# A change to a kernel

A Trainium2 kernel in raw Bass. Each change is traced through the code before it is run; then its result is given, and at the end why.

## The inputs

From the reference program:

~~~python
kernel_name = 'mk_flamingo_gated_d2_seqx_r8_cc55f9'
~~~

The reference program's inputs, by name, type and shape:

~~~text
x: float32 [16, 128, 128]
ctx_1024: float32 [16, 128, 128]
mask_BxS2_bf0: bool [16, 128]
g_xattn: float32 [2]
g_ffn: float32 [2]
L0_xattn_Wq: float32 [128, 128]
L0_xattn_bq: float32 [128]
L0_xattn_Wk: float32 [128, 128]
L0_xattn_bk: float32 [128]
L0_xattn_Wv: float32 [128, 128]
L0_xattn_bv: float32 [128]
L0_xattn_Wo: float32 [128, 128]
L0_xattn_bo: float32 [128]
L0_ffn_shared_up: float32 [1, 128, 512]
L0_ffn_shared_down: float32 [1, 512, 128]
L0_ffn_routed_up: float32 [8, 128, 512]
L0_ffn_routed_down: float32 [8, 512, 128]
L0_ffn_router_w: float32 [128, 8]
L1_xattn_Wq: float32 [128, 1024]
L1_xattn_Wk: float32 [128, 1024]
L1_xattn_Wv: float32 [128, 1024]
L1_xattn_Wo: float32 [1024, 128]
L1_xattn_bo: float32 [128]
L1_ffn_gate_w: float32 [8, 128]
L1_ffn_gate_b: float32 [8]
L1_ffn_w1: float32 [8, 512, 128]
L1_ffn_b1: float32 [8, 512]
L1_ffn_w2: float32 [8, 128, 512]
L1_ffn_b2: float32 [8, 128]
~~~

## The kernel

This version passes the check below. Parts that the changes do not touch are left out, as marked.

~~~python
from contextlib import ExitStack
import numpy as np
# ... lines 3 to 8 stand in the diff
ACT = mybir.ActivationFunctionType
AX = mybir.AxisListType.X
B, S, D = 16, 128, 128
HEADS = 16
DK = D // HEADS
DH = 64
INNER = HEADS * DH
F = 512
FC = F // 128
E = 8
G = 4
U = HEADS // G
PAIRS = B // 2
GROUPS = 4
GB = B // GROUPS
GT = GB * S
R = 8
ROW = D + 2
NTILES = [(uses * B * S + E * 127) // 128 for uses in (2, 1)]
EPS = 1e-5
FMAX = float(np.finfo(np.float32).max)
class Tools:
    def __init__(self, nc, ctx, tag, used):
        self.nc, self.ctx, self.tag, self.used = nc, ctx, tag, used
    def sb(self, name, shape, dt=F32):
        return self.ctx.enter_context(self.nc.sbuf_tensor(f"{self.tag}_{name}", shape, dt))
    def ps(self, name, shape, dt=F32):
        return self.ctx.enter_context(self.nc.psum_tensor(f"{self.tag}_{name}", shape, dt))
    def sem(self, name):
        self.used.append(self.nc.alloc_semaphore(f"{self.tag}_{name}"))
        return self.used[-1]
def wide(ap, n):
    return ap.unsqueeze(2).to_broadcast([ap.shape[0], ap.shape[1], n])
def rows(ap, m):
    return ap.unsqueeze(1).to_broadcast([ap.shape[0], m, ap.shape[1]])
def start_phase(nc, k, w):
    with ExitStack() as ctx:
# ... lines 46 to 51 left out
        def _(sp):
            sp.dma_start(k.x[:, :, :], w["xr"]).then_inc(x_loaded, 16)
            sp.dma_start(k.graw[:, 0:2], w["g_xattn"].partition_broadcast(128)).then_inc(loaded, 16)
            sp.dma_start(k.graw[:, 2:4], w["g_ffn"].partition_broadcast(128)).then_inc(loaded, 16)
            sp.dma_start(k.ident[:, :], w["ident"]).then_inc(loaded, 16)
            for layer, slots in enumerate(k.slots):
                sp.dma_start(slots.bitcast(I32), w[f"padding{layer}"]).then_inc(k.slots_set, 16)
        @block.scalar
        def _(act):
            act.wait_ge(loaded, 48)
            nc.scalar.activation(k.tg[:, :], k.graw[:, :], ACT.Tanh).then_inc(tanh_done, 1)
            act.wait_ge(tanh_done, 1)
        @block.vector
        def _(dve):
            nc.vector.memset(k.half[:, :], -0.5)
            dve.wait_ge(x_loaded, 16)
            with dve.Fori(0, B) as b:
                nc.vector.bn_stats(k.stats[:, b, :], k.x[:, b, :])
def norm_stats(nc, dve, k, own, ready):
    m0, m1 = k.stats[:, :, 1], k.stats[:, :, 4]
    v0, v1 = k.stats[:, :, 2], k.stats[:, :, 5]
    nc.vector.tensor_tensor(k.mean[:, :], m0, m1, ALU.add).then_inc(own, 1)
    nc.vector.tensor_tensor(k.diff[:, :], m0, m1, ALU.subtract).then_inc(own, 1)
    nc.vector.tensor_tensor(k.var[:, :], v0, v1, ALU.add).then_inc(own, 1)
    dve.wait_ge(own, 3)
    nc.vector.tensor_scalar(k.mean[:, :], k.mean[:, :], 0.5, None, ALU.mult).then_inc(own, 1)
    nc.vector.tensor_tensor(k.diff[:, :], k.diff[:, :], k.diff[:, :], ALU.mult).then_inc(own, 1)
    nc.vector.tensor_scalar(k.var[:, :], k.var[:, :], 1.0 / D, EPS, ALU.mult, ALU.add).then_inc(own, 1)
    dve.wait_ge(own, 6)
    nc.vector.scalar_tensor_tensor(out=k.var[:, :], in0=k.diff[:, :], scalar=0.25, in1=k.var[:, :],
                                   op0=ALU.mult, op1=ALU.add).then_inc(ready, 1)
def attention_phase(nc, k, w, layer):
    first = layer == 0
    scale = float(np.float32(1.0) / np.sqrt(np.float32(DK if first else DH)))
    earlier = list(k.used)
    OC = 1 if first else HEADS * DH // 128
    gate = 2 * 0 + layer
    with ExitStack() as ctx:
        t = Tools(nc, ctx, f"att{layer}", k.used)
        if first:
# ... lines 92 to 96 left out
            ones = t.sb("ones", [128, G, U, G, DK])
            bv = t.sb("bv", [128, S])
            oinv = [t.sb(f"oinv{i}", [128, S]) for i in range(2)]
        else:
            wo, bo, wv, wqk, causal, hidden = k.wo1, k.bo1, k.wv1, k.wqk, k.causal, k.hidden
        ctxT = [t.sb(f"ctxT{i}", [128, S]) for i in range(2)]
        xn = [t.sb(f"xn{i}", [128, D]) for i in range(2)]
        xnT = [t.sb(f"xnT{i}", [128, S]) for i in range(2)]
        if first:
            qT = [t.sb(f"qT{i}", [128, U, S]) for i in range(2)]
            kraw = [t.sb(f"kraw{i}", [128, S]) for i in range(2)]
            kT = [t.sb(f"kT{i}", [128, G, S]) for i in range(2)]
            v = [t.sb(f"v{i}", [128, G, U, G, DK]) for i in range(2)]
        else:
            qT = [t.sb(f"qT{i}", [128, HEADS, S]) for i in range(2)]
            v = [t.sb(f"v{i}", [128, INNER]) for i in range(2)]
            bias = [t.sb(f"bias{i}", [128, S]) for i in range(2)]
        oT = [t.sb(f"oT{i}", [128, OC, S]) for i in range(2)]
        probs = [t.sb(f"probs{i}", [128, G, S]) for i in range(2 * U)]
        top = [t.sb(f"top{i}", [128, G]) for i in range(2 * U)]
        total = [t.sb(f"total{i}", [128, G]) for i in range(2 * U)]
        inv = [t.sb(f"inv{i}", [128, G]) for i in range(2 * U)]
        pT = [t.sb(f"pT{i}", [128, G, S]) for i in range(2)]
        sc_ps = [t.ps(f"sc_ps{i}", [128, G, S]) for i in range(2)]
        t_ps = [t.ps(f"t_ps{i}", [128, G, S]) for i in range(2)]
# ... lines 122 to 127 left out
        norm_own = t.sem("norm_own")
# ... lines 129 to 132 left out
        xn_ready, xnT_made, xnT_ready = t.sem("xn_ready"), t.sem("xnT_made"), t.sem("xnT_ready")
        q_made, q_ready = t.sem("q_made"), t.sem("q_ready")
        v_made, v_ready = t.sem("v_made"), t.sem("v_ready")
        sc_made, top_ready, shifted = t.sem("sc_made"), t.sem("top_ready"), t.sem("shifted")
# ... lines 137 to 147 left out
        if not first:
            nc.clear_and_free_semaphores(earlier)
# ... lines 150 to 153 left out
        def batch(i, par, ahead=0):
# ... lines 155 to 182 left out
        def _(pe):
            def x_transpose(i, par, ahead):
                b, q = batch(i, par, ahead)
                pe.wait_ge(xn_ready, b + 1)
                if not (isinstance(b, int) and b == 0):
                    pe.wait_ge(q_ready, QE * b)
                nc.tensor.transpose(q_ps[:, 0, :], xn[q][:, :], k.ident[:, :]).then_inc(xnT_made, 1)
            def project_q(i, par, ahead, g):
# ... lines 191 to 197 left out
                for hh in range(G):
                    mm = nc.tensor.matmul(q_ps[:, hh, :], wqk[:, G * g + hh, :], xnT[q][:, :], start=True, stop=True)
                mm.then_inc(q_made, 1)
# ... lines 201 to 217 left out
            def scores(i, par, ahead, g):
# ... lines 219 to 225 left out
                if g >= 2 or not (isinstance(b, int) and b == 0):
                    pe.wait_ge(shifted if first else masked, U * b + g - 1)
# ... lines 228 to 231 left out
                for hh in range(G):
                    mm = nc.tensor.matmul(sc_ps[g % 2][:, hh, :], qT[q][:, G * g + hh, :], ctxT[q][:, :],
                                          start=True, stop=True)
                mm.then_inc(sc_made, 1)
            def turn_probs(i, par, g):
# ... lines 237 to 240 left out
                for hh in range(G):
                    mm = nc.tensor.transpose(t_ps[g % 2][:, hh, :], probs[U * q + g][:, hh, :], k.ident[:, :])
                mm.then_inc(pT_made, 1)
            def values(i, par, ahead, g):
# ... lines 245 to 247 left out
                if first:
# ... lines 249 to 252 left out
                    for hh in range(G):
                        mm = nc.tensor.matmul(o_ps[32 * g:32 * g + 32, 0, :],
                                              v[q][:, hh, g, :, :].rearrange("p a b -> p (a b)"),
                                              pT[g % 2][:, hh, :], start=(hh == 0), stop=(hh == G - 1))
                    for hh in range(G):
                        mm = nc.tensor.matmul(o_ps[32 * g:32 * g + 32, 1, :],
                                              ones[:, hh, g, :, :].rearrange("p a b -> p (a b)"),
                                              pT[g % 2][:, hh, :], start=(hh == 0), stop=(hh == G - 1))
                else:
                    if g or not (isinstance(b, int) and b == 0):
                        pe.wait_ge(o_ready, U * b + g)
                    for hh in range(G):
                        h = G * g + hh
                        r = 64 * (hh % 2)
                        mm = nc.tensor.matmul(o_ps[r:r + 64, hh // 2, :], v[q][:, DH * h:DH * h + DH],
                                              pT[g % 2][:, hh, :], start=True, stop=True)
                mm.then_inc(o_made, 1)
            def project_out(i, par, ahead):
# ... lines 271 to 276 left out
                for c in range(OC):
                    mm = nc.tensor.matmul(y_ps[:, 0, :], oT[q][:, c, :], wo[:, c, :], start=(c == 0), stop=(c == OC - 1))
                mm.then_inc(y_made, 1)
# ... lines 280 to 326 left out
            else:
                pe.wait_ge(k.wqk_ready, U)
                for par in range(2):
                    pe.wait_ge(xn_ready, par + 1)
                    nc.tensor.transpose(t_ps[par][:, 0, :], xn[par][:, :], k.ident[:, :]).then_inc(xnT_made, 1)
                def first_q(b, g):
# ... lines 333 to 337 left out
                    for hh in range(G):
                        mm = nc.tensor.matmul(spread[g][:, hh, :], wqk[:, G * g + hh, :], xnT[b][:, :], start=True, stop=True)
                    mm.then_inc(q_made, 1)
# ... lines 341 to 362 left out
        def _(act):
            def take_xnT(i, par, ahead, src=q_ps[:, 0, :]):
                b, q = batch(i, par, ahead)
                act.wait_ge(xnT_made, b + 1)
                if not (isinstance(i, int) and i == 0 and ahead == 0):
                    act.wait_ge(q_made, QE * (b - 1))
                nc.scalar.activation(xnT[q][:, :], src, ACT.Copy).then_inc(xnT_ready, 1)
# ... lines 370 to 375 left out
            def take_v(i, par, ahead, half, bank=kv_ps):
# ... lines 377 to 380 left out
                if first:
# ... lines 382 to 385 left out
                    nc.scalar.activation(out, src, ACT.Copy).then_inc(v_ready, 1)
                else:
                    nc.scalar.activation(v[q][:, half * 512:half * 512 + 512],
                                         bank[:, :, :].rearrange("p a b -> p (a b)"), ACT.Copy).then_inc(v_ready, 1)
            def take_q(i, par, ahead, g, bank=q_ps):
# ... lines 391 to 403 left out
                nc.scalar.activation(qT[q][:, G * g:G * g + G, :], bank[:, :, :], ACT.Copy).then_inc(q_ready, 1)
            def exponentials(i, par, ahead, g):
                b, q = batch(i, par, ahead)
                act.wait_ge(shifted, U * b + g + 1)
                p = probs[U * q + g][:, :, :]
                nc.scalar.activation(p, p, ACT.Exp, scale=scale).then_inc(exp_done, 1)
            def take_pT(i, par, g):
# ... lines 411 to 414 left out
                nc.scalar.activation(pT[g % 2][:, :, :], t_ps[g % 2][:, :, :], ACT.Copy).then_inc(pT_ready, 1)
# ... lines 416 to 465 left out
        def _(pool):
# ... lines 467 to 470 left out
            nc.gpsimd.tensor_tensor(k.rstd[:, :], k.var[:, :], k.half[:, :], ALU.pow).then_inc(rstd_ready, 1)
            pool.wait_ge(weights, 16 * NW)
            if first:
                pool.wait_ge(bo_full, 1)
                nc.gpsimd.memset(ones[:, :, :, :, :], 0.0).then_inc(base_own, 1)
                pool.wait_ge(base_own, 1)
                for hh in range(G):
                    nc.gpsimd.memset(ones[:, hh, :, hh, :], 1.0).then_inc(ones_set, 1)
            nc.gpsimd.tensor_scalar(bo[:, :], bo[:, :], k.tg[:, gate:gate + 1], None, ALU.mult).then_inc(base_own, 1)
            pool.wait_ge(base_own, 2 if first else 1)
            nc.gpsimd.tensor_tensor(k.base[:, :, :], k.x[:, :, :], rows(bo[:, :], B), ALU.add).then_inc(base_ready, 1)
            def mask_k(i, par, ahead):
# ... lines 483 to 486 left out
                nc.gpsimd.tensor_tensor(kT[q][:, :, :], rows(kraw[q][:, :], G), wide(headmask[:, :], S),
                                        ALU.mult).then_inc(k_ready, 1)
            def normalize(i, par, ahead, g):
# ... lines 490 to 492 left out
                nc.gpsimd.tensor_tensor(p, p, wide(inv[U * q + g][:, :], S), ALU.mult).then_inc(probs_ready, 1)
# ... lines 494 to 515 left out
        def _(dve):
            def norm(i, par, ahead):
                b, q = batch(i, par, ahead)
                if not (isinstance(i, int) and i == 0 and ahead == 0):
                    dve.wait_ge(xnT_made, b - 1)
                if isinstance(b, int):
                    mean, rstd, x = k.mean[:, b:b + 1], k.rstd[:, b:b + 1], k.x[:, b, :]
                else:
                    mean, rstd, x = k.mean[:, bass.ds(b, 1)], k.rstd[:, bass.ds(b, 1)], k.x[:, b, :]
                nc.vector.tensor_scalar(xn[q][:, :], x, mean, rstd, ALU.subtract, ALU.mult).then_inc(xn_ready, 1)
            def make_bias(i, par, ahead):
# ... lines 527 to 529 left out
                nc.vector.scalar_tensor_tensor(out=bias[q][:, :], in0=hidden[:, b, :], scalar=-FMAX,
                                               in1=causal[:, :], op0=ALU.mult, op1=ALU.min).then_inc(bias_ready, 1)
            def find_top(i, par, ahead, g):
# ... lines 533 to 538 left out
                if first:
                    nc.vector.tensor_reduce(top[U * q + g][:, :], sc_ps[g % 2][:, :, :], AX, ALU.max).then_inc(top_ready, 1)
                else:
                    dve.wait_ge(bias_ready, b + 1)
                    nc.vector.tensor_tensor(p, sc_ps[g % 2][:, :, :], rows(bias[q][:, :], G), ALU.add).then_inc(masked, 1)
                    dve.wait_ge(masked, n + 1)
                    nc.vector.tensor_reduce(top[U * q + g][:, :], p, AX, ALU.max).then_inc(top_ready, 1)
            def shift(i, par, ahead, g):
# ... lines 547 to 550 left out
                nc.vector.tensor_tensor(p, src, wide(top[U * q + g][:, :], S), ALU.subtract).then_inc(shifted, 1)
            def add_up(i, par, ahead, g):
                b, q = batch(i, par, ahead)
                dve.wait_ge(exp_done, U * b + g + 1)
                nc.vector.tensor_reduce(total[U * q + g][:, :], probs[U * q + g][:, :, :], AX, ALU.add).then_inc(total_ready, 1)
# ... lines 556 to 559 left out
            def take_o(i, par, ahead, g):
                b, q = batch(i, par, ahead)
                dve.wait_ge(o_made, U * b + g + 1)
                if not (isinstance(i, int) and i == 0 and par + ahead < 2):
                    dve.wait_ge(y_made, b - 1)
                if first:
                    nc.vector.reciprocal(oinv[q][:, :], o_ps[:, 1, :]).then_inc(oinv_ready, 1)
                    dve.wait_ge(oinv_ready, b + 1)
                    nc.vector.tensor_tensor(oT[q][:, 0, :], o_ps[:, 0, :], oinv[q][:, :], ALU.mult).then_inc(o_ready, 1)
                else:
                    nc.vector.tensor_copy(oT[q][:, 2 * g:2 * g + 2, :], o_ps[:, 0:2, :]).then_inc(o_ready, 1)
            def finish(i, par, ahead):
                b, q = batch(i, par, ahead)
                dve.wait_ge(y_made, b + 1)
                nc.vector.scalar_tensor_tensor(out=k.x[:, b, :], in0=y_ps[:, 0, :], scalar=k.tg[:, gate:gate + 1],
                                               in1=k.base[:, b, :], op0=ALU.mult, op1=ALU.add).then_inc(x_ready, 1)
# ... lines 576 to 579 left out
            def pair(i, is_first, is_last):
                for par in range(2):
                    has_before = not (is_first and par == 0)
                    has_next = not (is_last and par == 1)
                    for g in range(U):
                        if g == 0 and not is_last:
                            norm(i, par, 2)
# ... lines 587 to 594 left out
                        if has_next:
                            shift(i, par, 1, g)
# ... lines 597 to 616 left out
            norm_stats(nc, dve, k, norm_own, var_ready)
            if first:
# ... lines 619 to 622 left out
                nc.vector.tensor_scalar(bv[:, :], k.ident[:, :], 0.0, bqkv[:, 2:3], ALU.mult, ALU.add).then_inc(bv_ready, 1)
                dve.wait_ge(bv_made, 1)
                nc.vector.tensor_tensor(bo[:, :], y_ps[:, 0, :], bo[:, :], ALU.add).then_inc(bo_full, 1)
# ... lines 626 to 629 left out
            for par in range(2):
                norm(0, par, 0)
                if not first:
                    make_bias(0, par, 0)
            for g in range(U):
                find_top(0, 0, 0, g)
                shift(0, 0, 0, g)
# ... lines 637 to 641 left out
            with dve.Fori(1, PAIRS - 1) as i:
                pair(i, False, False)
            pair(PAIRS - 1, False, True)
            take_o(PAIRS, 0, -1, U - 1)
            finish(PAIRS, 0, -1)
            row_stats(PAIRS, 0, -1)
            dve.wait_ge(stats_ready, B)
def experts_phase(nc, k, w, layer):
    first = layer == 0
    gate = 2 + layer
    PICKS = 2 if first else 1
    NT = NTILES[layer]
    tg = k.tg[:, gate:gate + 1]
    slots_dram, out_dram = k.slots[layer], k.outs[layer]
    with ExitStack() as ctx:
        t = Tools(nc, ctx, f"ffn{layer}", k.used)
        router = t.sb("router", [128, E])
# ... lines 659 to 672 stand in the diff
        else:
            router_b = t.sb("router_b", [128, E])
# ... lines 675 to 685 stand in the diff
        tile_i = t.sb("tile_i", [128, NT], I32)
        xin = [t.sb(f"xin{i}", [128, ROW]) for i in range(R)]
        xt = [t.sb(f"xt{i}", [128, 128]) for i in range(2)]
        h = [t.sb(f"h{i}", [128, F]) for i in range(2)]
        hT = [t.sb(f"hT{i}", [128, FC, 128]) for i in range(2)]
        y = [t.sb(f"y{i}", [128, D]) for i in range(R)]
        z = t.sb("z", [128, PICKS, B, D])
# ... lines 693 to 712 stand in the diff
        xt_made, xt_ready, up_made, h_ready, turned, hT_ready, y_made, y_ready = (
            t.sem(n) for n in ("xt_made", "xt_ready", "up_made", "h_ready", "turned", "hT_ready", "y_made", "y_ready"))
        z_in = [t.sem(f"z_in{g}") for g in range(GROUPS)]
        z1_added, z_added, stats_ready, stored = t.sem("z1_added"), t.sem("z_added"), t.sem("stats_ready"), t.sem("stored")
        block = ctx.enter_context(nc.Block())
        NC = 7 if first else 8
        def all_tiles(step, engine):
            for r in range(R):
                step(r, 0, r, True)
            with engine.Fori(1, NT // R) as i:
                for r in range(R):
                    step(R * i + r, i, r, False)
            for r in range(NT % R):
                step(NT - NT % R + r, NT // R, r, False)
        def left(tile):
            return NT - 1 - tile if isinstance(tile, int) else 3
        @block.sync
        def _(sp):
# ... lines 731 to 737 stand in the diff
                sp.dma_start(dst, src).then_inc(consts, 16)
            if first:
                sp.dma_start(sup[:, :], w["shared_up"]).then_inc(shared_in, 16)
                sp.dma_start(sdown[:, :, :], w["shared_down"]).then_inc(shared_in, 16)
                for dst, src in [(wqT[:, :, :], w["wqT1"]), (wkT[:, :, :], w["wkT1"])]:
                    sp.dma_start(dst, src).then_inc(qk_in, 16)
                for dst, src in [(k.wv1[:, :], w["wv1"]), (k.wo1[:, :, :], w["wo1"]),
                                 (k.bo1[:, :], w["bo1"].partition_broadcast(128)), (k.causal[:, :], w["causal"]),
                                 (k.hidden[:, :, :], w["mask"].partition_broadcast(128))]:
                    sp.dma_start(dst, src).then_inc(k.att1_in, 16)
            sp.wait_ge(scattered, 16 * PICKS * B)
            def load(tile, i, r, is_first):
                if not is_first:
# ... lines 751 to 755 left out
            for g in range(GROUPS):
                for p in range(PICKS):
                    src = out_dram[p * B + GB * g:p * B + GB * g + GB].rearrange("b s d -> s b d")
                    sp.dma_start(z[:, p, GB * g:GB * g + GB, :], src).then_inc(z_in[g], 16)
            if not first:
                for g in range(GROUPS):
                    sp.wait_ge(z_added, g + 1)
                    sp.dma_start(w["out"][:, GB * g:GB * g + GB, :], k.x[:, GB * g:GB * g + GB, :]).then_inc(stored, 16)
# ... lines 764 to 784 stand in the diff
                    nc.tensor.matmul(sup_ps[c][:, :], sup[:, 128 * c:128 * c + 128],
                                     xT[:, GB * g:GB * g + GB, :].rearrange("p a b -> p (a b)"),
                                     start=True, stop=True).then_inc(sup_made, 1)
            def shared_down(g):
                pe.wait_ge(sh_ready, FC * (g + 1))
                if g >= 2:
                    pe.wait_ge(sdn_taken, g - 1)
                for s in range(GB):
                    for c in range(FC):
                        mm = nc.tensor.matmul(sdn_ps[g % 2][:, 128 * s:128 * s + 128], shT[g % 2][:, c, S * s:S * s + S],
                                              sdown[:, c, :], start=(c == 0), stop=(c == FC - 1))
# ... lines 796 to 804 stand in the diff
                shared_up(1)
                ranks()
                shared_down(0)
                pe.wait_ge(slots_ready, PICKS)
                for g in range(1, GROUPS):
                    if g + 1 < GROUPS:
# ... lines 811 to 813 left out
                for u in range(U):
                    for hh in range(G):
                        mm = nc.tensor.matmul(sup_ps[u][:, D * hh:D * hh + D], wqT[:, G * u + hh, :], wkT[:, G * u + hh, :],
                                              start=True, stop=True)
                    mm.then_inc(wqk_made, 1)
                pe.wait_ge(k.wqk_ready, U)
                pe.wait_ge(sdn_taken, GROUPS)
# ... lines 821 to 824 left out
            def turn_x(tile, i, r):
                pe.wait_ge(tile_in[r], 16 * (i + 1))
                if not (isinstance(tile, int) and tile == 0):
                    pe.wait_ge(xt_ready, tile)
                nc.tensor.transpose(tr_ps, xin[r][:, 0:D], k.ident[:, :]).then_inc(xt_made, 1)
            def expert_of(tile):
                at = tile_i[0:1, tile:tile + 1] if isinstance(tile, int) else tile_i[0:1, bass.ds(tile, 1)]
                return pe.value_load(at, min_val=0, max_val=E - 1)
            def up(tile, r):
                e = expert_of(tile)
                pe.wait_ge(xt_ready, tile + 1)
                if not (isinstance(tile, int) and tile < 2):
                    pe.wait_ge(h_ready, tile - 1)
                nc.tensor.matmul(up_ps[r % 2][:, :], xt[r % 2][:, :], k.wup[:, e, :], start=True, stop=True).then_inc(up_made, 1)
            def turn_h(tile, r):
                pe.wait_ge(h_ready, tile + 1)
                if not (isinstance(tile, int) and tile < 2):
                    pe.wait_ge(hT_ready, tile - 1)
                for c in range(FC):
                    mm = nc.tensor.transpose(turn_ps[r % 2][:, 128 * c:128 * c + 128], h[r % 2][:, 128 * c:128 * c + 128], k.ident[:, :])
                mm.then_inc(turned, 1)
            def down(tile, r):
                e = expert_of(tile)
                pe.wait_ge(hT_ready, tile + 1)
                if not (isinstance(tile, int) and tile < 2):
                    pe.wait_ge(y_ready, tile - 1)
                for c in range(FC):
                    mm = nc.tensor.matmul(y_ps[r % 2][:, 0:D], hT[r % 2][:, c, :], k.wdn[:, e, c, :], start=(c == 0), stop=(c == FC - 1))
                mm.then_inc(y_made, 1)
            def step(tile, i, r, is_first):
                if left(tile) >= 3:
                    turn_x(tile + 3, i + (r + 3) // R, (r + 3) % R)
                if left(tile) >= 2:
                    up(tile + 2, r + 2)
                if left(tile) >= 1:
                    turn_h(tile + 1, r + 1)
                down(tile, r)
            for r in range(3):
                turn_x(r, 0, r)
                if r < 2:
                    up(r, r)
            turn_h(0, 0)
# ... lines 867 to 886 stand in the diff
                        act.wait_ge(sdn_made, g - 1)
                    for c in range(FC):
                        act.wait_ge(sup_made, FC * g + c + 1)
                        nc.scalar.activation(shT[g % 2][:, c, :], sup_ps[c][:, :], ACT.Gelu).then_inc(sh_ready, 1)
                for u in range(U):
                    act.wait_ge(wqk_made, u + 1)
                    nc.scalar.activation(k.wqk[:, G * u:G * u + G, :].rearrange("p h d -> p (h d)"), sup_ps[u][:, :],
                                         ACT.Copy).then_inc(k.wqk_ready, 1)
            def take_x(tile, r):
                act.wait_ge(xt_made, tile + 1)
                if not (isinstance(tile, int) and tile < 2):
                    act.wait_ge(up_made, tile - 1)
                nc.scalar.activation(xt[r % 2][:, :], tr_ps, ACT.Copy).then_inc(xt_ready, 1)
            def hidden(tile, r):
                act.wait_ge(turned, tile + 1)
                if not (isinstance(tile, int) and tile < 2):
# ... lines 903 to 905 left out
            def step(tile, i, r, is_first):
                if left(tile) >= 3:
                    take_x(tile + 3, r + 3)
                if left(tile) >= 1:
                    hidden(tile + 1, r + 1)
            for r in range(3):
                take_x(r, r)
            hidden(0, 0)
            all_tiles(step, act)
        @block.gpsimd
        def _(pool):
            pool.wait_ge(var_ready, 1)
            nc.gpsimd.tensor_tensor(k.rstd[:, :], k.var[:, :], k.half[:, :], ALU.pow).then_inc(rstd_ready, 1)
# ... lines 919 to 935 stand in the diff
            def put(tile, i, r, is_first):
                pool.wait_ge(y_ready, tile + 1)
                pool.wait_ge(tile_in[r], 16 * (i + 1))
                pool.sem_inc(puts_begun, 1)
                nc.gpsimd.indirect_dma_start(out_dram.rearrange("b s d -> (b s) d"),
                                             bass.IndirectOffsetOnAxis(xin[r][:, D:D + 1].bitcast(I32), 0),
                                             y[r][:, :], None).then_inc(tile_out[r], 16)
            all_tiles(put, pool)
        @block.vector
        def _(dve):
# ... lines 946 to 982 stand in the diff
            step(V.tensor_tensor(pr[:, :, :], pr[:, :, :], wide(total[:, :], E), ALU.mult))
            def pick(prob, m, idx, onehot):
                step(V.tensor_reduce(m[:, :], prob, AX, ALU.max))
                step(V.tensor_tensor(tmp[:, :, :], prob, wide(m[:, :], E), ALU.is_lt))
                step(V.scalar_tensor_tensor(out=tmp[:, :, :], in0=tmp[:, :, :], scalar=float(E), in1=it, op0=ALU.mult, op1=ALU.add))
                step(V.tensor_reduce(idx[:, :], tmp[:, :, :], AX, ALU.min))
                step(V.tensor_tensor(onehot, it, wide(idx[:, :], E), ALU.is_equal))
            pick(pr[:, :, :], m1, i1, o1[:, :, :])
            step(V.scalar_tensor_tensor(out=o2[:, :, :], in0=o1[:, :, :], scalar=-2.0, in1=pr[:, :, :], op0=ALU.mult, op1=ALU.add))
            pick(o2[:, :, :], m2, i2, o2[:, :, :])
# ... lines 993 to 999 stand in the diff
                step(V.tensor_tensor(i2[:, :], i2[:, :], top[:, :], ALU.mult))
# ... lines 1001 to 1047 stand in the diff
                    V.scalar_tensor_tensor(out=xg, in0=sdn_ps[g % 2][:, :].rearrange("p (b d) -> p b d", d=D), scalar=tg,
                                           in1=xg, op0=ALU.mult, op1=ALU.add).then_inc(sdn_taken, 1)
            else:
                dve.wait_ge(plan_ready, 1)
                dve.wait_ge(k.bias_in, 32)
            def expert_of(tile):
                at = tile_i[0:1, tile:tile + 1] if isinstance(tile, int) else tile_i[0:1, bass.ds(tile, 1)]
                return dve.value_load(at, min_val=0, max_val=E - 1)
            def take_h(tile, r):
# ... lines 1057 to 1059 left out
                if not (isinstance(tile, int) and tile < 2):
# ... lines 1061 to 1063 left out
                else:
                    V.tensor_tensor(h[r % 2][:, :], up_ps[r % 2][:, :], k.b1[:, e, :], ALU.add).then_inc(h_ready, 1)
            def take_y(tile, i, r, is_first):
# ... lines 1067 to 1069 left out
                if not is_first:
                    dve.wait_ge(tile_out[r], 16 * i)
                if first:
                    dve.wait_ge(tile_in[r], 16 * (i + 1))
                    V.tensor_scalar(y[r][:, :], y_ps[r % 2][:, 0:D], xin[r][:, D + 1:D + 2], None, ALU.mult).then_inc(y_ready, 1)
                else:
                    V.tensor_tensor(y[r][:, :], y_ps[r % 2][:, 0:D], k.b2[:, e, :], ALU.add).then_inc(y_ready, 1)
            def tile_step(tile, i, r, is_first):
                if left(tile) >= 2:
                    take_h(tile + 2, r + 2)
                take_y(tile, i, r, is_first)
# ... lines 1081 to 1083 left out
            if first:
                dve.wait_ge(sdn_taken, GROUPS)
            for g in range(GROUPS):
                dve.wait_ge(z_in[g], 16 * PICKS)
                xg = k.x[:, GB * g:GB * g + GB, :]
                if first:
                    V.tensor_tensor(xg, z[:, 0, GB * g:GB * g + GB, :], xg, ALU.add).then_inc(z1_added, 1)
                    dve.wait_ge(z1_added, g + 1)
                    V.tensor_tensor(xg, z[:, 1, GB * g:GB * g + GB, :], xg, ALU.add).then_inc(z_added, 1)
                    dve.wait_ge(z_added, g + 1)
                    for b in range(GB * g, GB * g + GB):
                        V.bn_stats(k.stats[:, b, :], k.x[:, b, :]).then_inc(stats_ready, 1)
                else:
                    V.scalar_tensor_tensor(out=xg, in0=z[:, 0, GB * g:GB * g + GB, :], scalar=tg, in1=xg,
                                           op0=ALU.mult, op1=ALU.add).then_inc(z_added, 1)
class Kept:
    pass
def flamingo(nc, w):
    with ExitStack() as ctx:
# ... lines 1103 to 1107 left out
        k.ident = t.sb("ident", [128, 128])
        k.graw = t.sb("graw", [128, 4])
        k.tg = t.sb("tg", [128, 4])
        k.half = t.sb("half", [128, B])
        k.stats = t.sb("stats", [128, B, 6])
        k.mean, k.diff, k.var, k.rstd = (t.sb(n, [128, B]) for n in ("mean", "diff", "var", "rstd"))
# ... lines 1114 to 1116 left out
        k.causal = t.sb("causal", [128, S])
        k.hidden = t.sb("hidden", [128, B, S], U8)
        k.att1_in, k.wqk_ready = t.sem("att1_in"), t.sem("wqk_ready")
        k.wup = t.sb("wup", [128, E, F])
        k.wdn = t.sb("wdn", [128, E, FC, D])
        k.b1, k.b2 = t.sb("b1", [128, E, F]), t.sb("b2", [128, E, D])
# ... lines 1123 to 1125 left out
        k.outs = [nc.dram_tensor(f"outs{i}", ((2 - i) * B + NTILES[i], S, D), F32, kind="Internal").ap() for i in range(2)]
# ... lines 1127 to 1131 left out
def kernel(x, ctx_1024, mask_BxS2_bf0, g_xattn, g_ffn, L0_xattn_Wq, L0_xattn_bq, L0_xattn_Wk, L0_xattn_bk,
# ... lines 1133 to 1137 left out
    def a(v):
        return np.asarray(v)
    head = np.arange(128) // DK % G
    padding = [np.zeros((n, 128, ROW), np.int32) for n in NTILES]
    for layer in range(2):
        padding[layer][:, :, D] = (2 - layer) * B * S + np.arange(128 * NTILES[layer]).reshape(-1, 128)
    data = {
# ... lines 1145 to 1148 left out
        "ident": np.eye(128, dtype=np.float32),
        "headmask": (head[:, None] == np.arange(G)[None]).astype(np.float32),
        "causal": np.where(np.arange(S)[None] > np.arange(S)[:, None], np.float32(-FMAX), np.float32(0)),
        "iota": np.arange(E, dtype=np.float32),
        "wq0": a(L0_xattn_Wq).T, "wk0": a(L0_xattn_Wk).T, "wv0": a(L0_xattn_Wv).T,
        "bqkv0": np.stack([a(L0_xattn_bq), a(L0_xattn_bk), a(L0_xattn_bv)], 1),
# ... lines 1155 to 1161 left out
        "shared_down": a(L0_ffn_shared_down)[0].reshape(FC, 128, D).transpose(1, 0, 2),
        "up0": a(L0_ffn_routed_up).transpose(1, 0, 2),
        "down0": a(L0_ffn_routed_down).reshape(E, FC, 128, D).transpose(2, 0, 1, 3),
        "up1": a(L1_ffn_w1).transpose(2, 0, 1),
        "down1": a(L1_ffn_w2).transpose(0, 2, 1).reshape(E, FC, 128, D).transpose(2, 0, 1, 3),
        "b1": a(L1_ffn_b1), "b2": a(L1_ffn_b2),
# ... lines 1168 to 1174 stand in the diff
    nc = bacc.Bacc("TRN2", target_bir_lowering=False, num_devices=1)
    arrays, w = {}, {}
    for name, v in data.items():
        v = np.ascontiguousarray(v)
        arrays[f"in_{name}"] = v
        w[name] = nc.dram_tensor(f"in_{name}", v.shape, mybir.dt.from_np(v.dtype), kind="ExternalInput").ap()
    w["out"] = nc.dram_tensor("out", (S, B, D), F32, kind="ExternalOutput").ap()
    flamingo(nc, w)
    r = run_bass_kernel_spmd(nc, [arrays], core_ids=[0])
    return np.ascontiguousarray(r.results[0]["out"].transpose(1, 0, 2))
~~~

## The check

Each version is built for the chip and then run in the instruction-level simulator with its race detector on. The run must end, and the outputs must be finite and agree with the reference within bounds. A version can fail by a data race, a semaphore race, a deadlock, NaN or inf, wrong values, a read of memory that it has not written, or a refusal by the build. The simulator fills memory that was never written with NaN and refuses most reads of bytes that still belong to an earlier tile.

## Change 1, to the kernel above

~~~diff
--- before.py
+++ after.py
@@ -3,6 +3,7 @@
 import concourse.bass as bass
 from concourse import mybir
 F32 = mybir.dt.float32
+BF16 = mybir.dt.bfloat16
 U8 = mybir.dt.uint8
 I32 = mybir.dt.int32
 ALU = mybir.AluOpType
@@ -659,14 +660,13 @@
         iota = t.sb("iota", [128, E])
         iota_tile = t.sb("iota_tile", [128, NT])
         edges = t.sb("edges", [128, B])
+        earlier = t.sb("earlier", [128, E, E])
         before = t.sb("before", [128, 128])
-        ones = t.sb("ones", [128, 128])
+        before16, ones16 = t.sb("before16", [128, 128], BF16), t.sb("ones16", [128, 128], BF16)
         ids = t.sb("ids", [128, PICKS, B], I32)
         rowbuf = [t.sb(f"rowbuf{p}", [128, B, ROW]) for p in range(PICKS)]
-        xn = [t.sb(f"xn{i}", [128, D]) for i in range(2)]
-        xrT = [t.sb(f"xrT{i}", [128, S]) for i in range(2)]
+        xT = t.sb("xT", [128, B, S])
         if first:
-            xT = t.sb("xT", [128, B, S])
             sup, sdown = t.sb("sup", [128, F]), t.sb("sdown", [128, FC, D])
             shT = [t.sb(f"shT{i}", [128, FC, GT]) for i in range(2)]
             wqT, wkT = t.sb("wqT", [DH, HEADS, D]), t.sb("wkT", [DH, HEADS, D])
@@ -675,11 +675,9 @@
             weight = t.sb("weight", [128, B])
         pr, o1, o2, tmp = (t.sb(n, [128, B, E]) for n in ("pr", "o1", "o2", "tmp"))
         top, total, m1, i1, m2, i2 = (t.sb(n, [128, B]) for n in ("top", "total", "m1", "i1", "m2", "i2"))
-        uses = t.sb("uses", [128, B, E])
-        count = t.sb("count", [128, E, B])
-        upto = [t.sb(f"upto{i}", [128, E, B]) for i in range(2)]
-        tiles = t.sb("tiles", [128, E])
-        tupto = [t.sb(f"tupto{i}", [128, E]) for i in range(2)]
+        uses = t.sb("uses", [128, B, E], BF16)
+        tiles, uses_of, starts, ends = (t.sb(n, [128, E]) for n in ("tiles", "uses_of", "starts", "ends"))
+        tiles_before = t.sb("tiles_before", [128, E, E])
         slot = [t.sb(f"slot{p}", [128, B], I32) for p in range(PICKS)]
         at = t.sb("at", [128, NT, E])
         tile_e = t.sb("tile_e", [128, NT])
@@ -693,20 +691,22 @@
         bank = [t.ps(f"bank{i}", [128, 512]) for i in range(8)]
         tr_ps = bank[6][:, 0:128]
         lg_ps = bank[7][:, 0:B * E].rearrange("p (b e) -> p b e", e=E)
-        rank_ps = bank[5][:, 0:B * E]
-        count_ps = bank[5][:, 128:128 + B * E]
+        first_tr_ps = [bank[6], bank[4]]
+        rank_ps, count_ps = bank[5][:, 0:B * E], bank[6][:, 0:B * E]
         sup_ps, sdn_ps = bank[0:4], bank[4:6]
         up_ps, turn_ps, y_ps = bank[0:2], bank[2:4], bank[4:6]
         consts, shared_in = t.sem("consts"), t.sem("shared_in")
         norm_own, var_ready, rstd_ready = t.sem("norm_own"), t.sem("var_ready"), t.sem("rstd_ready")
-        xn_ready, xnT_made, xr_ready = t.sem("xn_ready"), t.sem("xnT_made"), t.sem("xr_ready")
+        xnT_made, xT_ready = t.sem("xnT_made"), t.sem("xT_ready")
+        counts16_ready, counted, copied, gates_ready = (t.sem(n) for n in ("counts16_ready", "counted", "copied", "gates_ready"))
         rows_ready, lg_made, shifted, e_ready, own = (t.sem(n) for n in ("rows_ready", "lg_made", "shifted", "e_ready", "own"))
         uses_ready, rank_made, slots_ready, ids_set, scattered, plan_ready = (
             t.sem(n) for n in ("uses_ready", "rank_made", "slots_ready", "ids_set", "scattered", "plan_ready"))
+        if not first:
+            weight_ready, weighted = t.sem("weight_ready"), t.sem("weighted")
         if first:
             qk_in, wqk_made = t.sem("qk_in"), t.sem("wqk_made")
-            xT_ready, sup_made, sh_ready, sdn_made, sdn_taken = (
-                t.sem(n) for n in ("xT_ready", "sup_made", "sh_ready", "sdn_made", "sdn_taken"))
+            sup_made, sh_ready, sdn_made, sdn_taken = (t.sem(n) for n in ("sup_made", "sh_ready", "sdn_made", "sdn_taken"))
         tile_in = [t.sem(f"tile_in{i}") for i in range(R)]
         puts_begun = t.sem("puts_begun")
         tile_out = [t.sem(f"tile_out{i}") for i in range(R)]
@@ -731,7 +731,7 @@
             loads = [(router[:, :], w[f"router{layer}"]), (iota[:, :], w["iota"].partition_broadcast(128)),
                      (iota_tile[:, :], w["iota_tile"][0:NT].partition_broadcast(128)),
                      (edges[:, :], w["edges"].partition_broadcast(128)), (before[:, :], w["before"]),
-                     (ones[:, :], w["ones"]), (ids[:, :, :], w["ids"][:, 0:PICKS, :])]
+                     (earlier[:, :, :], w["earlier"].partition_broadcast(128)), (ids[:, :, :], w["ids"][:, 0:PICKS, :])]
             if not first:
                 loads += [(router_b[:, :], w["router_b1"].partition_broadcast(128))]
             for dst, src in loads:
@@ -764,21 +764,27 @@
                 sp.wait_ge(stored, 16 * GROUPS)
         @block.tensor
         def _(pe):
-            def turn_pair(i, is_first):
-                for par in range(2):
-                    b = 2 * i + par
-                    pe.wait_ge(xn_ready, b + 1)
-                    if not (is_first and par == 0):
-                        pe.wait_ge(xr_ready, b)
-                    nc.tensor.transpose(tr_ps, xn[par][:, :], k.ident[:, :]).then_inc(xnT_made, 1)
-                    pe.wait_ge(xr_ready, b + 1)
-                    nc.tensor.matmul(lg_ps[:, b, :], xrT[par][:, :], router[:, :], start=True, stop=True).then_inc(lg_made, 1)
+            def turn_group(g):
+                if g >= 2:
+                    pe.wait_ge(xT_ready, g - 1)
+                for s in range(GB):
+                    b = GB * g + s
+                    pe.wait_ge(rows_ready, b + 1)
+                    mm = nc.tensor.transpose(first_tr_ps[g % 2][:, S * s:S * s + S], rowbuf[0][:, b, 0:D], k.ident[:, :])
+                mm.then_inc(xnT_made, 1)
+            def logits(g):
+                pe.wait_ge(xT_ready, g + 1)
+                for b in range(GB * g, GB * g + GB):
+                    mm = nc.tensor.matmul(lg_ps[:, b, :], xT[:, b, :], router[:, :], start=True, stop=True)
+                mm.then_inc(lg_made, 1)
             pe.wait_ge(consts, 16 * NC)
-            turn_pair(0, True)
-            with pe.Fori(1, PAIRS) as i:
-                turn_pair(i, False)
+            turn_group(0)
+            for g in range(GROUPS):
+                if g + 1 < GROUPS:
+                    turn_group(g + 1)
+                logits(g)
             def shared_up(g):
-                pe.wait_ge(xT_ready, GB * (g + 1))
+                pe.wait_ge(xT_ready, g + 1)
                 for c in range(FC):
                     if g:
                         pe.wait_ge(sh_ready, FC * (g - 1) + c + 1)
@@ -796,9 +802,13 @@
                 mm.then_inc(sdn_made, 1)
             def ranks():
                 pe.wait_ge(uses_ready, 1)
+                pe.wait_ge(counts16_ready, 2)
                 u = uses[:, :, :].rearrange("p b e -> p (b e)")
-                nc.tensor.matmul(rank_ps, before[:, :], u, start=True, stop=True)
-                nc.tensor.matmul(count_ps, ones[:, :], u, start=True, stop=True).then_inc(rank_made, 1)
+                nc.tensor.matmul(count_ps, ones16[:, :], u, start=True, stop=True).then_inc(counted, 1)
+                nc.tensor.matmul(rank_ps, before16[:, :], u, start=True, stop=False)
+                for back in range(1, B):
+                    mm = nc.tensor.matmul(rank_ps[:, back * E:], ones16[:, :], u[:, 0:(B - back) * E], start=False, stop=(back == B - 1))
+                mm.then_inc(rank_made, 1)
             if first:
                 pe.wait_ge(shared_in, 32)
                 shared_up(0)
@@ -867,20 +877,20 @@
             all_tiles(step, pe)
         @block.scalar
         def _(act):
-            def take(b, par, is_first):
-                act.wait_ge(xnT_made, b + 1)
-                if not is_first:
-                    act.wait_ge(lg_made, b - 1)
-                    if first:
-                        act.wait_ge(xT_ready, b - 1)
-                nc.scalar.activation(xrT[par][:, :], tr_ps, ACT.Copy).then_inc(xr_ready, 1)
-            for par in range(2):
-                take(par, par, True)
-            with act.Fori(1, PAIRS) as i:
-                for par in range(2):
-                    take(2 * i + par, par, False)
+            for g in range(GROUPS):
+                act.wait_ge(xnT_made, g + 1)
+                nc.scalar.activation(xT[:, GB * g:GB * g + GB, :].rearrange("p b s -> p (b s)"), first_tr_ps[g % 2][:, :],
+                                     ACT.Copy).then_inc(xT_ready, 1)
+            if first:
+                act.wait_ge(rows_ready, B)
+                nc.scalar.activation(rowbuf[1][:, :, 0:D], rowbuf[0][:, :, 0:D], ACT.Copy).then_inc(copied, 1)
             act.wait_ge(shifted, 1)
             nc.scalar.activation(pr[:, :, :], pr[:, :, :], ACT.Exp).then_inc(e_ready, 1)
+            if not first:
+                act.wait_ge(weight_ready, 1)
+                for b in range(B):
+                    nc.scalar.activation(rowbuf[0][:, b, 0:D], rowbuf[0][:, b, 0:D], ACT.Copy,
+                                         scale=weight[:, b:b + 1]).then_inc(weighted, 1)
             if first:
                 for g in range(GROUPS):
                     if g >= 2:
@@ -919,17 +929,18 @@
             pool.wait_ge(consts, 16 * NC)
             for p in range(PICKS):
                 nc.gpsimd.tensor_copy(rowbuf[p][:, :, D].bitcast(I32), ids[:, p, :]).then_inc(ids_set, 1)
-            if first:
-                with pool.Fori(0, PAIRS) as i:
-                    for par in range(2):
-                        pool.wait_ge(xr_ready, 2 * i + par + 1)
-                        nc.gpsimd.tensor_copy(xT[:, 2 * i + par, :], xrT[par][:, :]).then_inc(xT_ready, 1)
+            nc.gpsimd.memset(ones16[:, :], 1.0).then_inc(counts16_ready, 1)
+            nc.gpsimd.tensor_copy(before16[:, :], before[:, :]).then_inc(counts16_ready, 1)
             pool.wait_ge(ids_set, PICKS)
             pool.wait_ge(k.slots_set, 32)
             for p in range(PICKS):
                 pool.wait_ge(slots_ready, p + 1)
-                pool.wait_ge(rows_ready, B if p == 0 else B + 1)
+                pool.wait_ge(gates_ready, 1)
+                if first:
+                    pool.wait_ge(copied, p) if p else pool.wait_ge(rows_ready, B)
                 for b in range(B):
+                    if not first:
+                        pool.wait_ge(weighted, b + 1)
                     nc.gpsimd.indirect_dma_start(slots_dram.rearrange("t s c -> (t s) c"),
                                                  bass.IndirectOffsetOnAxis(slot[p][:, b:b + 1], 0),
                                                  rowbuf[p][:, b, :], None).then_inc(scattered, 16)
@@ -946,37 +957,23 @@
             V = nc.vector
             norm_stats(nc, dve, k, norm_own, var_ready)
             dve.wait_ge(rstd_ready, 1)
-            def norm(i, is_first):
-                for par in range(2):
-                    b = 2 * i + par
-                    if not is_first:
-                        dve.wait_ge(xnT_made, b - 1)
-                    mean = k.mean[:, b:b + 1] if isinstance(b, int) else k.mean[:, bass.ds(b, 1)]
-                    rstd = k.rstd[:, b:b + 1] if isinstance(b, int) else k.rstd[:, bass.ds(b, 1)]
-                    V.tensor_scalar(xn[par][:, :], k.x[:, b, :], mean, rstd, ALU.subtract, ALU.mult).then_inc(xn_ready, 1)
-                    V.tensor_scalar(rowbuf[0][:, b, 0:D], k.x[:, b, :], mean, rstd, ALU.subtract, ALU.mult).then_inc(rows_ready, 1)
-            norm(0, True)
-            with dve.Fori(1, PAIRS) as i:
-                norm(i, False)
-            dve.wait_ge(rows_ready, B)
-            if first:
-                V.tensor_copy(rowbuf[1][:, :, 0:D], rowbuf[0][:, :, 0:D]).then_inc(rows_ready, 1)
-                V.scalar_tensor_tensor(out=k.x[:, :, :], in0=rowbuf[0][:, :, 0:D], scalar=tg, in1=k.x[:, :, :],
-                                       op0=ALU.mult, op1=ALU.add).then_inc(norm_own, 1)
+            with dve.Fori(0, B) as b:
+                V.tensor_scalar(rowbuf[0][:, b, 0:D], k.x[:, b, :], k.mean[:, bass.ds(b, 1)], k.rstd[:, bass.ds(b, 1)],
+                                ALU.subtract, ALU.mult).then_inc(rows_ready, 1)
             made = [0]
             def step(ins):
                 made[0] += 1
                 ins.then_inc(own, 1)
                 dve.wait_ge(own, made[0])
-            dve.wait_ge(lg_made, B)
+            dve.wait_ge(lg_made, GROUPS)
             dve.wait_ge(consts, 16 * NC)
             it = rows(iota[:, :], B)
-            if first:
-                step(V.tensor_copy(pr[:, :, :], lg_ps))
-            else:
+            lg = lg_ps
+            if not first:
                 step(V.tensor_tensor(pr[:, :, :], lg_ps, rows(router_b[:, :], B), ALU.add))
-            step(V.tensor_reduce(top[:, :], pr[:, :, :], AX, ALU.max))
-            V.tensor_tensor(pr[:, :, :], pr[:, :, :], wide(top[:, :], E), ALU.subtract).then_inc(shifted, 1)
+                lg = pr[:, :, :]
+            step(V.tensor_reduce(top[:, :], lg, AX, ALU.max))
+            V.tensor_tensor(pr[:, :, :], lg, wide(top[:, :], E), ALU.subtract).then_inc(shifted, 1)
             dve.wait_ge(e_ready, 1)
             step(V.tensor_reduce(total[:, :], pr[:, :, :], AX, ALU.add))
             step(V.reciprocal(total[:, :], total[:, :]))
@@ -993,7 +990,7 @@
             if first:
                 V.tensor_tensor(uses[:, :, :], o1[:, :, :], o2[:, :, :], ALU.add).then_inc(uses_ready, 1)
                 V.tensor_scalar(rowbuf[0][:, :, D + 1], m1[:, :], tg, None, ALU.mult)
-                V.tensor_scalar(rowbuf[1][:, :, D + 1], m2[:, :], tg, None, ALU.mult)
+                V.tensor_scalar(rowbuf[1][:, :, D + 1], m2[:, :], tg, None, ALU.mult).then_inc(gates_ready, 1)
             else:
                 step(V.tensor_scalar(i2[:, :], i2[:, :], 1.0, None, ALU.add))
                 step(V.tensor_scalar(top[:, :], m2[:, :], 0.0, None, ALU.is_gt))
@@ -1001,47 +998,32 @@
                 step(V.scalar_tensor_tensor(out=i1[:, :], in0=i2[:, :], scalar=-1.0, in1=i1[:, :], op0=ALU.add, op1=ALU.max))
                 V.tensor_tensor(uses[:, :, :], it, wide(i1[:, :], E), ALU.is_equal).then_inc(uses_ready, 1)
                 dve.wait_ge(uses_ready, 1)
+                V.memset(rowbuf[0][:, :, D + 1], 0.0).then_inc(gates_ready, 1)
                 step(V.tensor_tensor(o2[:, :, :], uses[:, :, :], pr[:, :, :], ALU.mult))
-                step(V.tensor_reduce(weight[:, :], o2[:, :, :], AX, ALU.add))
-                V.tensor_tensor(rowbuf[0][:, :, 0:D], rowbuf[0][:, :, 0:D], wide(weight[:, :], D), ALU.mult)
-                V.memset(rowbuf[0][:, :, D + 1], 0.0)
+                V.tensor_reduce(weight[:, :], o2[:, :, :], AX, ALU.add).then_inc(weight_ready, 1)
+            dve.wait_ge(counted, 1)
+            step(V.tensor_reduce(uses_of[:, :], count_ps.rearrange("p (b e) -> p e b", e=E), AX, ALU.add))
+            step(V.tensor_tensor(tmp[:, :, :].rearrange("p b e -> p e b"), wide(uses_of[:, :], B), rows(edges[:, :], E), ALU.is_gt))
+            step(V.tensor_reduce(tiles[:, :], tmp[:, :, :].rearrange("p b e -> p e b"), AX, ALU.add))
+            step(V.tensor_tensor(tiles_before[:, :, :], rows(tiles[:, :], E), earlier[:, :, :], ALU.mult))
+            step(V.tensor_reduce(starts[:, :], tiles_before[:, :, :], AX, ALU.add))
             dve.wait_ge(rank_made, 1)
-            step(V.tensor_copy(count[:, :, :], count_ps.rearrange("p (b e) -> p e b", e=E)))
-            now = count
-            for n, shift in enumerate((1, 2, 4, 8)):
-                new = upto[n % 2]
-                V.tensor_copy(new[:, :, 0:shift], now[:, :, 0:shift]).then_inc(own, 1)
-                made[0] += 1
-                step(V.tensor_tensor(new[:, :, shift:B], now[:, :, shift:B], now[:, :, 0:B - shift], ALU.add))
-                now = new
-            through = now
-            step(V.tensor_tensor(at[:, 0:B, :].rearrange("p b e -> p e b"), wide(through[:, :, B - 1], B), rows(edges[:, :], E), ALU.is_gt))
-            step(V.tensor_reduce(tiles[:, :], at[:, 0:B, :].rearrange("p b e -> p e b"), AX, ALU.add))
-            now = tiles
-            for n, shift in enumerate((1, 2, 4)):
-                new = tupto[n % 2]
-                V.tensor_copy(new[:, 0:shift], now[:, 0:shift]).then_inc(own, 1)
-                made[0] += 1
-                step(V.tensor_tensor(new[:, shift:E], now[:, shift:E], now[:, 0:E - shift], ALU.add))
-                now = new
-            ends = now
-            spare = tupto[1]
-            step(V.tensor_tensor(spare[:, :], ends[:, :], tiles[:, :], ALU.subtract))
-            step(V.tensor_tensor(count[:, :, :], through[:, :, :], count[:, :, :], ALU.subtract))
-            step(V.scalar_tensor_tensor(out=count[:, :, :], in0=wide(spare[:, :], B), scalar=128.0, in1=count[:, :, :],
-                                        op0=ALU.mult, op1=ALU.add))
-            step(V.tensor_tensor(tmp[:, :, :], rank_ps.rearrange("p (b e) -> p b e", e=E),
-                                 count[:, :, :].rearrange("p e b -> p b e"), ALU.add))
+            step(V.scalar_tensor_tensor(out=tmp[:, :, :], in0=rows(starts[:, :], B), scalar=128.0,
+                                        in1=rank_ps.rearrange("p (b e) -> p b e", e=E), op0=ALU.mult, op1=ALU.add))
             for p in range(PICKS):
                 onehot = (o1 if p == 0 else o2) if first else uses
                 step(V.tensor_tensor(pr[:, :, :], onehot[:, :, :], tmp[:, :, :], ALU.mult))
                 step(V.tensor_reduce(top[:, :], pr[:, :, :], AX, ALU.add))
                 V.tensor_copy(slot[p][:, :], top[:, :]).then_inc(slots_ready, 1)
                 dve.wait_ge(slots_ready, p + 1)
+            step(V.tensor_tensor(ends[:, :], starts[:, :], tiles[:, :], ALU.add))
             step(V.tensor_tensor(at[:, :, :], rows(ends[:, :], NT), wide(iota_tile[:, :], E), ALU.is_le))
             step(V.tensor_reduce(tile_e[:, :], at[:, :, :], AX, ALU.add))
             V.tensor_scalar(tile_i[:, :], tile_e[:, :], float(E - 1), None, ALU.min).then_inc(plan_ready, 1)
             if first:
+                V.scalar_tensor_tensor(out=k.x[:, :, :], in0=rowbuf[0][:, :, 0:D], scalar=tg, in1=k.x[:, :, :],
+                                       op0=ALU.mult, op1=ALU.add).then_inc(norm_own, 1)
+                dve.wait_ge(norm_own, 7)
                 for g in range(GROUPS):
                     dve.wait_ge(sdn_made, g + 1)
                     xg = k.x[:, GB * g:GB * g + GB, :]
@@ -1168,7 +1150,7 @@
         "iota_tile": np.arange(max(NTILES), dtype=np.float32),
         "edges": 128 * np.arange(B, dtype=np.float32),
         "before": (np.arange(128)[:, None] < np.arange(128)[None]).astype(np.float32),
-        "ones": np.ones((128, 128), np.float32),
+        "earlier": (np.arange(E)[None] < np.arange(E)[:, None]).astype(np.float32),
         "ids": (np.arange(S)[:, None, None] + 128 * (np.arange(2)[None, :, None] * B + np.arange(B)[None, None])).astype(np.int32),
         "padding0": padding[0], "padding1": padding[1],
     }
~~~

### Trace

1. The hunks in order.
 - BF16 name added.
 - SBUF: `earlier`, `before16`, `ones16`, `tiles_before`, `uses_of`, `starts`, `ends` added; `uses` becomes bf16; `xT` in both layers; `xn`, `xrT`, `count`, `upto`, `tupto`, `ones` removed.
 - PSUM: `first_tr_ps` = banks 6 and 4; `count_ps` moves to bank 6; rank stays in bank 5.
 - Semaphores: `xT_ready` for both layers, `counts16_ready`, `counted`, `copied`, `gates_ready`, `weight_ready`, `weighted`.
 - SP: the `ones` load becomes `earlier`.
 - PE: transposes by group of 4, a rank chain.
 - ACT: xT copy, row copy or weighting.
 - Pool: bf16 constants, new waits.
 - DVE: one norm loop, new plan arithmetic, later residual add.
 - Data: `earlier` replaces `ones`.

2. Loads. Router, iota, iota_tile, edges, before, earlier and ids make 7, plus `router_b` in layer 1 makes 8. `NC = 7 if first else 8` matches. `earlier` is [E, E] broadcast to [128, E, E], the tile's shape. No other printed use of `w["ones"]` remains; attention's `ones` is memset.

3. Space. Layer 0 drops xn, xrT (2048 B), count and upto (1536 B) and adds 256 B for `earlier`, 256 B for `tiles_before` and small vectors, so it shrinks. Layer 1 gains xT (8192 B) but has no shT (16 KiB), sup or sdown, which layer 0 fits. No pressure arises.

4. Norm and transposes. DVE writes `rowbuf[0][:, b, 0:D]`, `rows_ready` reaching 16. PE for b = 0 waits 1, for b = 15 waits 16. Group 0 goes to bank 6, group 1 to bank 4; group 2 waits `xT_ready` 1 (bank 6 emptied), group 3 waits 2. ACT waits `xnT_made` g + 1, incremented by the last transpose; matmuls finish in program order on PE, so all four are in. `logits(g)` waits `xT_ready` g + 1, and bank 7 is written by PE alone until `lg_made` reaches 4.

5. Does DVE lose an ordering with the removed `dve.wait_ge(rows_ready, B)`? Its later read of rowbuf[0] is the residual add. Before it stands `dve.wait_ge(lg_made, GROUPS)`, whose last increment follows PE's wait for `rows_ready` 16. The chain covers both the read of rowbuf and the overwrite of k.x.

6. Bank reuse afterwards. `count_ps` in bank 6: ACT's last read there is group 2, and PE passed `xT_ready` 4 in `logits(3)`. `shared_down(0)` writes bank 4, whose group 3 was emptied by the same wait. `shared_down(1)` writes bank 5 after `slots_ready` reaches PICKS, and DVE's only read of rank precedes those increments. Tile transposes into bank 6 wait on `tile_in`, which follows the scatters and so the slots, later than the read of counts. DVE may read bank 6 while PE fills bank 5: distinct banks, no collision.

7. The rank chain. The first matmul, start=True, covers columns 0..127 of bank 5. back = 1 adds u[:, 0:120] at 8..127; back = 8 adds u[:, 0:64] at 64..127; back = 15 adds u[:, 0:8] at 120..127. Batch b receives counts of batches 0..b-1. The Trainium skill's PSUM page says a matmul without first_mm adds where the written bit is set; the bits were all set by the first one, and no other start touches bank 5 in between. The stop falls on a narrower range: the same page says last_mm behaves as 0x0 on the chip. All operands are bf16 holding 0 or 1, so sums in fp32 are exact.

8. Plan arithmetic. `uses_of` sums counts over b. `tiles` counts edges 128·j below it, j up to 15, and at most 2048 uses give 16 tiles. `earlier[e, e']` is 1 for e' < e, so reducing the last axis yields the exclusive prefix: expert 0 gets 0, expert 7 the sum of the first seven. tmp = 128·starts + rank equals the old through − count + 128·spare + rank. `ends` = starts + tiles. Each producer is under `step` or has a wait on its own semaphore, so each same-engine read has its wait. Each DVE instruction has at most one PSUM tensor: `lg_ps` with top, rank with starts.

9. Bf16 constants. Pool memsets `ones16` and copies `before16` after `consts`; PE waits `counts16_ready` 2 and `uses_ready` 1. `uses` is an elementwise output, not a reduction, so no low-precision accumulation appears.

10. Layer 0 scatter. p = 0 waits `slots_ready` 1, `gates_ready`, `rows_ready` 16; p = 1 waits `copied` 1. Is rowbuf[0]'s gate column, written without an increment, covered? The following gate write on the same strict FIFO carries `gates_ready`, and the later `slots_ready` follows further waited DVE work. ACT copies columns 0:D, Pool writes D, DVE writes D + 1: disjoint bytes.

11. Layer 1 weighting. ACT multiplies rowbuf[0] in place. Could PE still be reading? ACT already waited `xnT_made` 4, and that also carries DVE's writes. It waits `weight_ready`; the scale is a [128, 1] pointer, which the skill's ScalarE page allows. Pool waits `weighted` b + 1 per scatter and `gates_ready` for the zeroed column. Weight formation reads `o2` after a step.

12. Cycles? In layer 0 ACT needs `rows_ready`, then `shifted`, then `sup_made` 1. PE has issued `shared_up(0)` by then; `shared_up(1)` waits `sh_ready`, which ACT gives after Exp. DVE reaches `uses_ready` after Exp, then waits `counted` and `rank_made`, which PE issues in `ranks()` without needing DVE further. Pool needs nothing from PE's tile loop before scattering. The layer 1 placement of `ranks()` is left out.

13. Residual. `norm_stats` increments `norm_own` 3 + 3 times, the last going to `ready`; the residual add makes 7, and `dve.wait_ge(norm_own, 7)` precedes the sdn additions into k.x. The z additions come later, so the sum is unchanged.

14. Weighing. No fault follows from the printed lines. The riskiest new access is DVE's read of `rank_ps` after the overlapping accumulate chain, closed by `dve.wait_ge(rank_made, 1)` on the last matmul; next is ACT's in-place write of rowbuf, closed by its earlier `act.wait_ge(xnT_made, g + 1)`. What doubt is left lies in the narrower stop and the unseen lines. The version is expected to pass.

Verdict before the run: it passes the check (chance of passing: 85 in 100).

### Result

The version passed the check.

## Why change 1 passed

A near version failed with a data race:

~~~text
RaceCondition: Single-core race (core 0)
READ(kept_x) without proper synchronization with prior op WRITE(kept_x) which is DVE instruction #295, but this READ is only synchronized with DVE instructions through #293.
[cut]
~~~

From that version to this one:

~~~diff
--- before.py
+++ after.py
@@ -1024,4 +1024,5 @@
                 V.scalar_tensor_tensor(out=k.x[:, :, :], in0=rowbuf[0][:, :, 0:D], scalar=tg, in1=k.x[:, :, :],
                                        op0=ALU.mult, op1=ALU.add).then_inc(norm_own, 1)
+                dve.wait_ge(norm_own, 7)
                 for g in range(GROUPS):
                     dve.wait_ge(sdn_made, g + 1)
~~~

The place most easily broken is the residual add, now DVE's last write to `k.x` before the group loop. In that loop `V.scalar_tensor_tensor(out=xg, ..., in1=xg` reads the same buffer. For groups 0 and 1 `dve.wait_ge(sdn_made, g + 1)` does not order DVE behind the residual add, since PE's matmuls there do not depend on it. The line that keeps it right is `dve.wait_ge(norm_own, 7)`: `norm_stats` increments `norm_own` six times (its last instruction goes to `ready`), and the residual add makes seven.

The near version lacks only that line. Its message names a READ of `kept_x` against DVE's own WRITE #295, synchronized only through #293. Likely the write is the residual add, the read is group 0's, and #293 is the `tile_e` reduction, the last instruction under `step`.

In the kernel before the change the add stood before the plan arithmetic, so the many `step` waits on later DVE work covered it.

The rule that a same-engine read after write on DVE needs synchronization comes from the message. The skill's VectorE page agrees that the DRAIN does not make it safe, but its measured stale bytes are a write's tail or a [P, 1] statistic read as the next op's scalar operand, and one intervening op removes them. Group 0 reads the first 512 of 2048 elements, so chip harm is open (not run).

The trace in hindsight. The forecast was right. Step 13 decided it: it counted "3 + 3" increments, took the residual add as the seventh, and placed `dve.wait_ge(norm_own, 7)` before the sdn additions, which is the one line the near version lacks. Step 14 ranked the `rank_ps` read as riskiest instead, so the deciding place was closed but not put first. The pass settles, for the checker only, the doubt about the narrower stop in the rank chain and the gate column covered through `gates_ready`. Step 12 left layer 1's `ranks()` placement to unseen lines; the run shows no deadlock there.

To carry over. When an in-place update moves to just before a same-engine reader of that buffer, check which later waits used to cover it and whether a wait on its own semaphore now stands between them, with the count recounted.
